# A change to a kernel

A Trainium2 kernel in Tile for eight cores. Each change is traced through the code before it is run; then its result is given, and at the end why.

## The reference

~~~python
import numpy as np
import jax
import jax.numpy as jnp
def _softmax(x, axis=-1):
    return jax.nn.softmax(x, axis=axis)
def _gelu(x):
    return jax.nn.gelu(x, approximate=True)
def _silu(x):
    return jax.nn.silu(x)
def _sigmoid(x):
    return jax.nn.sigmoid(x)
def _layernorm(x, axis=-1, eps=1e-05):
    m = jnp.mean(x, axis=axis, keepdims=True)
    v = jnp.var(x, axis=axis, keepdims=True)
    return (x - m) / jnp.sqrt(v + eps)
def _scatter_add(tgt, idx, src, axis=0):
    return tgt.at[idx].add(src)
def _segment_sum(src, seg, n):
    return jax.ops.segment_sum(src, seg, n)
kernel_name = 'mk_adaln_d1_jaxref_r8_9bf67d'
def setup_float32(seed: int=0):
    np.random.seed(seed)
    _w = jnp.asarray
    def _L0_attn_setup():
        import jax, jax.numpy as jnp
        import numpy as np
        DMODEL = 256
        HEADS = 16
        DHEAD = DMODEL // HEADS
        key = jax.random.key(0)
        ks = jax.random.split(key, 9)
        s = 0.02
        x = jax.random.normal(ks[0], (4, 256, DMODEL), dtype=jnp.float32)
        Wq = jax.random.normal(ks[1], (DMODEL, DMODEL), dtype=jnp.float32) * s
        bq = jax.random.normal(ks[2], (DMODEL,), dtype=jnp.float32) * s
        Wk = jax.random.normal(ks[3], (DMODEL, DMODEL), dtype=jnp.float32) * s
        bk = jax.random.normal(ks[4], (DMODEL,), dtype=jnp.float32) * s
        Wv = jax.random.normal(ks[5], (DMODEL, DMODEL), dtype=jnp.float32) * s
        bv = jax.random.normal(ks[6], (DMODEL,), dtype=jnp.float32) * s
        Wo = jax.random.normal(ks[7], (DMODEL, DMODEL), dtype=jnp.float32) * s
        bo = jax.random.normal(ks[8], (DMODEL,), dtype=jnp.float32) * s
        return {'x': x, 'Wq': Wq, 'bq': bq, 'Wk': Wk, 'bk': bk, 'Wv': Wv, 'bv': bv, 'Wo': Wo, 'bo': bo}
    _L0_attn_in = _L0_attn_setup()
    def _L0_ffn_setup():
        import jax, jax.numpy as jnp
        import numpy as np
        NUM_EXPERTS = 8
        TOP_K = 2
        EMB = 256
        MLP = 512
        B, S = (4, 128)
        key = jax.random.key(0)
        ks = jax.random.split(key, 5)
        scale_x = 1.0
        return {'x': jax.random.normal(ks[0], (B, S, EMB), dtype=jnp.float32), 'gate_kernel': jax.random.normal(ks[1], (EMB, NUM_EXPERTS), dtype=jnp.float32) / np.sqrt(EMB), 'w0_kernel': jax.random.normal(ks[2], (NUM_EXPERTS, EMB, MLP), dtype=jnp.float32) / np.sqrt(EMB), 'w1_kernel': jax.random.normal(ks[3], (NUM_EXPERTS, EMB, MLP), dtype=jnp.float32) / np.sqrt(EMB), 'wo_kernel': jax.random.normal(ks[4], (NUM_EXPERTS, MLP, EMB), dtype=jnp.float32) / np.sqrt(MLP)}
    _L0_ffn_in = _L0_ffn_setup()
    _L0_c = _w((lambda *s: np.random.randn(*s).astype(np.float32) * 0.05)(4, 256))
    _L0_wmod = _w((lambda *s: np.random.randn(*s).astype(np.float32) * 0.05)(256, 6 * 256) * 256 ** (-0.5))
    _d = {'L0_attn_x': _L0_attn_in['x'], 'L0_attn_Wq': _L0_attn_in['Wq'], 'L0_attn_bq': _L0_attn_in['bq'], 'L0_attn_Wk': _L0_attn_in['Wk'], 'L0_attn_bk': _L0_attn_in['bk'], 'L0_attn_Wv': _L0_attn_in['Wv'], 'L0_attn_bv': _L0_attn_in['bv'], 'L0_attn_Wo': _L0_attn_in['Wo'], 'L0_attn_bo': _L0_attn_in['bo'], 'L0_ffn_gate_kernel': _L0_ffn_in['gate_kernel'], 'L0_ffn_w0_kernel': _L0_ffn_in['w0_kernel'], 'L0_ffn_w1_kernel': _L0_ffn_in['w1_kernel'], 'L0_ffn_wo_kernel': _L0_ffn_in['wo_kernel'], 'L0_c': _L0_c, 'L0_wmod': _L0_wmod}
    _x0 = _d['L0_attn_x']
    _d['L0_attn_x'] = jax.random.normal(jax.random.fold_in(jax.random.key(0), 1), (4, 256, 256), dtype=_x0.dtype)
    del _x0
    return _d
def reference_float32(L0_attn_x, L0_attn_Wq, L0_attn_bq, L0_attn_Wk, L0_attn_bk, L0_attn_Wv, L0_attn_bv, L0_attn_Wo, L0_attn_bo, L0_ffn_gate_kernel, L0_ffn_w0_kernel, L0_ffn_w1_kernel, L0_ffn_wo_kernel, L0_c, L0_wmod):
    def _L0_attn_ref(x, Wq, bq, Wk, bk, Wv, bv, Wo, bo):
        import jax, jax.numpy as jnp
        import numpy as np
        DMODEL = 256
        HEADS = 16
        DHEAD = DMODEL // HEADS
        b, l, _ = x.shape
        q = (x @ Wq + bq).reshape(b, l, HEADS, DHEAD)
        k = (x @ Wk + bk).reshape(b, l, HEADS, DHEAD)
        v = (x @ Wv + bv).reshape(b, l, HEADS, DHEAD)
        a = jnp.einsum('blhd,bLhd->bhlL', q, k) * (1.0 / DHEAD)
        a = jax.nn.softmax(a, axis=-1)
        prefinal = jnp.einsum('bhlL,bLhd->blhd', a, v)
        out = prefinal.reshape(b, l, HEADS * DHEAD) @ Wo + bo
        return out
    def _L0_ffn_ref(x, gate_kernel, w0_kernel, w1_kernel, wo_kernel):
        import jax, jax.numpy as jnp
        import numpy as np
        NUM_EXPERTS = 8
        TOP_K = 2
        EMB = 256
        MLP = 512
        B, S = (4, 128)
        gate_logits = jnp.einsum('bsd,de->bse', x, gate_kernel)
        top_k_weights, top_k_indices = jax.lax.top_k(gate_logits, TOP_K)
        top_k_weights = jax.nn.softmax(top_k_weights.astype(jnp.float32), axis=-1).astype(x.dtype)
        one_hot = jax.nn.one_hot(top_k_indices, NUM_EXPERTS, dtype=x.dtype)
        combine = jnp.einsum('bsk,bske->bse', top_k_weights, one_hot)
        h0 = jnp.einsum('bsd,edm->bsem', x, w0_kernel)
        h1 = jnp.einsum('bsd,edm->bsem', x, w1_kernel)
        inter = jax.nn.silu(h0) * h1
        out = jnp.einsum('bse,bsem,emd->bsd', combine, inter, wo_kernel)
        return out
    x = L0_attn_x
    mod = (_silu(L0_c) @ L0_wmod).reshape(L0_c.shape[0], 6, 1, -1)
    sa, ca, ga, sb, cb, gb = (mod[:, 0], mod[:, 1], mod[:, 2], mod[:, 3], mod[:, 4], mod[:, 5])
    ga = (2 * (ga >= 0) - 1) * jnp.maximum(jnp.abs(ga), 0.25)
    gb = (2 * (gb >= 0) - 1) * jnp.maximum(jnp.abs(gb), 0.25)
    h = _layernorm(x, axis=-1) * (1 + ca) + sa
    x = x + ga * _L0_attn_ref(h, L0_attn_Wq, L0_attn_bq, L0_attn_Wk, L0_attn_bk, L0_attn_Wv, L0_attn_bv, L0_attn_Wo, L0_attn_bo)
    h = _layernorm(x, axis=-1) * (1 + cb) + sb
    x = x + gb * _L0_ffn_ref(h, L0_ffn_gate_kernel, L0_ffn_w0_kernel, L0_ffn_w1_kernel, L0_ffn_wo_kernel)
    return x
_drawn_inputs = setup_float32
def setup_float32(seed=0):
    import zlib
    import numpy as np
    out = dict(_drawn_inputs(seed))
    spreads = {}
    factors = {'L0_attn_Wq': 8.0,
     'L0_attn_bq': 8.0,
     'L0_attn_Wk': 8.0,
     'L0_attn_bk': 8.0,
     'L0_attn_Wv': 8.0,
     'L0_attn_bv': 8.0,
     'L0_attn_Wo': 8.0,
     'L0_attn_bo': 7.72}
    for name, (base, spread) in spreads.items():
        noise = np.random.default_rng([zlib.crc32(name.encode()), seed]).standard_normal(out[name].shape)
        drawn = base * np.exp(spread * noise) if base else spread * noise
        out[name] = jnp.asarray(drawn.astype(out[name].dtype))
    for name, factor in factors.items():
        out[name] = (out[name] * factor).astype(out[name].dtype)
    return out
def setup_inputs():
    return {k: jnp.asarray(v).astype(jnp.bfloat16) for k, v in setup_float32(0).items()}
def reference(**inputs):
    out = reference_float32(**{k: v.astype(jnp.float32) for k, v in inputs.items()})
    return jax.tree.map(lambda v: v.astype(jnp.bfloat16), out)
~~~

## The kernel

This version passes the check below.

~~~python
import concourse.bass as bass
from concourse import mybir
from concourse.libnrt import (
    PhysicalAddress,
    get_dma_mask_from_physical,
    logical_to_physical_core_id,
)
AF = mybir.ActivationFunctionType
ALU = mybir.AluOpType
AX = mybir.AxisListType
ET = mybir.EngineType
BF = mybir.dt.bfloat16
F32 = mybir.dt.float32
N_EXPERTS = 8
N_DENSE = 2
CAP = 64
BANK = 2048
def input_shard_spec():
    batch = ("core_a", "core_b")
    return {"L0_attn_x": (batch, None, None), "L0_c": (batch, None)}
def kernel(tc, ins, outs):
    nc = tc.nc
    with (
        tc.sbuf_pool(name="sb", bufs=1) as sb,
        tc.psum_pool(name="ps", bufs=1) as ps,
        nc.allow_non_contiguous_dma(reason="bias and condition columns"),
        nc.allow_low_precision(reason="bf16 operands"),
    ):
        every = sb.tile([128, 8, 256], BF, name="every")
        with tc.manual_schedule(engines={ET.PE, ET.DVE, ET.Activation, ET.SP, ET.Pool}):
            mine, spid = compute(tc, nc, sb, ps, ins, outs)
        gather(tc, nc, every, mine, spid, outs[0])
def gather(tc, nc, every, mine, spid, out):
    with tc.collective(replica_groups=[list(range(8))], shared_outs=[every[:]], sems=1) as cc:
        (recv,) = cc.sems
        for arm in tc.SwitchCoreId([ET.Pool], n=256):
            rank = arm.logical % 8
            me = int(arm) % 128
            core = lambda r: logical_to_physical_core_id(arm.logical - rank + r, arm.node_id_4, trn_type="TRN2")
            if rank == 0:
                cc.wait_entry_barrier(synchronizes=[])
                total = sum(bin(get_dma_mask_from_physical(core(r), me)).count("1") for r in range(1, 8))
                cc.wait_inc(recv, total, acquire=[every[:]])
            else:
                pa = PhysicalAddress.from_phys(core(0))
                cc.remote_dma(
                    every[:, rank, :], mine[:], remote_sem=recv, pid=pa.pnc, routing_id=pa.rid,
                    dma_engine_mask=get_dma_mask_from_physical(me, core(0)),
                )
    o_view = out.rearrange("b (h p) d -> p (b h) d", p=128)
    nc.scalar.dma_start(out=o_view[:, 0, :], in_=mine[:])
    nc.sync.dma_start(out=o_view[:, 1:8, :], in_=every[:, 1:8, :], cond=spid == 0)
def rsqrt(dve, pool, out, var, tmp, mhalf):
    dve.tensor_scalar_add(tmp, var, 1e-5)
    pool.tensor_tensor(out, tmp, mhalf, op=ALU.pow)
def compute(tc, nc, sb, ps, ins, outs):
    pe, dve, act, pool = nc.tensor, nc.vector, nc.scalar, nc.gpsimd
    def bank(name, shape, b, dtype=F32):
        return ps.tile(shape, dtype, name=name, offset=b * BANK)
    def tile(name, shape, dtype=BF):
        return sb.tile(shape, dtype, name=name)
    x, c, wmod = ins["L0_attn_x"], ins["L0_c"], ins["L0_wmod"]
    x_sb = tile("x_sb", [128, 2, 256])
    nc.sync.dma_start(out=x_sb[:], in_=x[0].rearrange("(t p) d -> p t d", p=128))
    cT = tile("cT", [128, 2])
    act.dma_start(out=cT[:], in_=c[0].rearrange("(k p) -> p k", p=128))
    wm = tile("wm", [128, 2, 1536])
    wm_src = wmod.rearrange("(k p) n -> p k n", p=128)
    def load_mod(lo, hi):
        nc.sync.dma_start(out=wm[:, :, lo:hi], in_=wm_src[:, :, lo:hi])
    def load_w(name):
        t = tile("w" + name, [128, 2, 256])
        nc.sync.dma_start(out=t[:], in_=ins["L0_attn_W" + name].rearrange("(k p) n -> p k n", p=128))
        return t
    bpad = tile("bpad", [1, 2, 16, 32])
    brow = tile("brow", [1, 256])
    def load_bpad(i, name):
        nc.sync.dma_start(out=bpad[:, i, :, 0:16], in_=ins["L0_attn_b" + name].rearrange("(h j) -> h j", j=16).unsqueeze(0))
    warm = tile("warm", [128, 512])
    dve.memset(warm[:], 0.0)
    wq_pad = tile("wq_pad", [128, 2, 16, 32])
    wk_pad = tile("wk_pad", [128, 2, 16, 32])
    mpad = tile("mpad", [128, 4, 2, 4, 32])
    v_sb = tile("v_sb", [128, 2, 16, 17])
    one = tile("one", [1, 128])
    dve.memset(bpad[:, :, :, 16:32], 0.0)
    dve.memset(bpad[:, 1, :, 16:17], 1.0)
    dve.memset(one[:], 1.0)
    dve.memset(wk_pad[:], 0.0)
    dve.memset(wq_pad[:], 0.0)
    mhalf = tile("mhalf", [128, 2], F32)
    onef = tile("onef", [128, 1], F32)
    pool.memset(mhalf[:], -0.5)
    pool.memset(onef[:], 1.0)
    eps = tile("eps", [128, 1], F32)
    pool.memset(eps[:], 1e-5)
    ident = tile("ident", [128, 128])
    pool.memset(ident[:], 1.0)
    pool.affine_select(
        out=ident[:], in_=ident[:], compare_op=ALU.is_equal, fill=0.0, base=0,
        pattern=[[-1, 128]], channel_multiplier=1,
    )
    pool.memset(mpad[:], 0.0)
    pool.memset(v_sb[:, :, :, 16:17], 1.0)
    ppid = pe.partition_id()
    load_mod(0, 512)
    wk = load_w("k")
    wq = load_w("q")
    load_bpad(1, "k")
    load_bpad(0, "q")
    wv = load_w("v")
    load_mod(512, 768)
    load_mod(768, 1280)
    load_mod(1280, 1536)
    wo = load_w("o")
    nc.sync.dma_start(out=brow[:], in_=ins["L0_attn_bo"][:].unsqueeze(0))
    bvb = tile("bvb", [128, 2])
    nc.sync.dma_start(out=bvb[:], in_=ins["L0_attn_bv"].rearrange("(k p) -> p k", p=128))
    gate = tile("gate", [128, 2, 8])
    nc.sync.dma_start(out=gate[:], in_=ins["L0_ffn_gate_kernel"].rearrange("(k p) n -> p k n", p=128))
    w0s, w1s, wos = ([tile(f"{n}_{e}", [128, k, m]) for e in range(N_EXPERTS)] for n, k, m in (("w0", 2, 512), ("w1", 2, 512), ("wo", 4, 256)))
    def load_e(n, t, e):
        nc.sync.dma_start(out=t[e][:], in_=ins[f"L0_ffn_{n}_kernel"][e].rearrange("(k p) n -> p k n", p=128))
    for es in ((0,), (1,), (2, 3), (4, 5), (6, 7)):
        for e in es:
            load_e("w0", w0s, e)
            load_e("w1", w1s, e)
        for e in es:
            load_e("wo", wos, e)
    spid = nc.sync.partition_id()
    def warm_up(b, n, cols=512):
        w_ps = bank(f"warm_ps{b}", [128, 512], b)
        for _ in range(n):
            pe.matmul(w_ps[:, 0:cols], warm[:, 0:128], warm[:, 0:cols], start=True, stop=True)
    warm_up(7, 5)
    cth = tile("cth", [128, 2], F32)
    sc = tile("sc", [128, 2])
    act.activation(cth[:], cT[:], AF.Tanh, scale=0.5)
    st1 = tile("st1", [128, 2, 6], F32)
    mv1 = tile("mv1", [128, 2, 2], F32)
    ve1 = tile("ve1", [128, 2], F32)
    rs1 = tile("rs1", [128, 2], F32)
    dve.bn_stats(st1[:, 0, :], x_sb[:, 0, :])
    dve.bn_stats(st1[:, 1, :], x_sb[:, 1, :])
    dve.bn_aggr(mv1[:, 0, :], st1[:, 0, :])
    dve.bn_aggr(mv1[:, 1, :], st1[:, 1, :])
    dve.scalar_tensor_tensor(sc[:], cth[:], 1.0, cT[:], op0=ALU.add, op1=ALU.mult)
    rsqrt(dve, pool, rs1[:], mv1[:, :, 1], ve1[:], mhalf[:])
    xc = tile("xc", [128, 2, 256])
    dg = tile("dg", [128, 2, 128])
    dve.tensor_scalar(xc[:, 0, :], x_sb[:, 0, :], mv1[:, 0, 0:1], None, op0=ALU.subtract)
    dve.tensor_scalar(xc[:, 1, :], x_sb[:, 1, :], mv1[:, 1, 0:1], None, op0=ALU.subtract)
    for t in range(2):
        dve.tensor_scalar(dg[:, t, :], ident[:], rs1[:, t : t + 1], None, op0=ALU.mult)
    sc_bc = tile("sc_bc", [128, 2, 128])
    pool.tensor_copy(sc_bc[:], sc[:].unsqueeze(2).broadcast_to([128, 2, 128]))
    tri = tile("tri", [128, 128])
    slot = tile("slot", [128, CAP], F32)
    iota8 = tile("iota8", [128, 8], F32)
    pool.iota(iota8[:], pattern=[[1, 8]], base=0, channel_multiplier=0, allow_small_or_imprecise_dtypes=True)
    pool.memset(tri[:], 1.0)
    pool.affine_select(
        out=tri[:], in_=tri[:], compare_op=ALU.is_ge, fill=0.0, base=0, pattern=[[1, 128]], channel_multiplier=-1,
    )
    pool.iota(slot[:], pattern=[[1, CAP]], base=1, channel_multiplier=0, allow_small_or_imprecise_dtypes=True)
    pool.memset(slot[:, 20:], 1000.0)
    modT_ps = bank("modT_ps", [128, 12], 0)
    def mod_cols(dst, j0, j1):
        for j in range(j0, j1):
            for k in range(2):
                pe.matmul(dst[:, j - j0 : j - j0 + 1], wm[:, k, j * 128 : j * 128 + 128], sc[:, k : k + 1], start=k == 0, stop=k == 1)
    mod_cols(modT_ps, 0, 4)
    modT = tile("modT", [128, 4], F32)
    act.mul(modT[:, 0:2], modT_ps[:, 0:2], 0.5)
    act.activation(modT[:, 2:4], modT_ps[:, 2:4], AF.Identity, scale=0.5, bias=onef[:])
    dve.tensor_copy(wk_pad[:, :, :, 0:16], wk[:].rearrange("p k (h j) -> p k h j", j=16))
    dve.tensor_copy(wq_pad[:, :, :, 0:16], wq[:].rearrange("p k (h j) -> p k h j", j=16))
    warm_up(7, 1)
    warm_up(7, 1, 128)
    hT = tile("hT", [128, 2, 256])
    hT_ps = [bank(f"hT_ps{k}", [128, 256], 2 + k) for k in range(2)]
    for t in range(2):
        for k in (1, 0):
            pe.matmul(hT_ps[k][:, t * 128 : t * 128 + 128], xc[:, t, k * 128 : k * 128 + 128], dg[:, t, :], start=True, stop=True)
    act.activation(hT[:, 1, :], hT_ps[1][:], AF.Identity, scale=modT[:, 3:4], bias=modT[:, 1:2])
    dve.tensor_scalar(hT[:, 0, :], hT_ps[0][:], modT[:, 2:3], modT[:, 0:1], op0=ALU.mult, op1=ALU.add)
    own = bass.ds((ppid % 2) * 128, 128)
    q_ps = [bank(f"q_ps{u}", [128, 2, 128], 1 + 3 * u) for u in range(2)]
    k_ps = [bank(f"k_ps{ch}", [128, 256], b) for ch, b in enumerate((2, 3, 5, 6))]
    q_sb = tile("q_sb", [128, 4, 128])
    k_sb = tile("k_sb", [128, 4, 256])
    def head_cols(w, k, ch):
        return w[:, k, ch * 4 : ch * 4 + 4, :].rearrange("p h j -> p (h j)")
    def bias_row(b, ch):
        return bpad[:, b, ch * 4 : ch * 4 + 4, :].rearrange("o h j -> o (h j)")
    qkb = tile("qkb", [128, 2, 4], F32)
    for b in range(2):
        for ch in range(4):
            pe.matmul(modT_ps[:, 4 + 4 * b + ch : 5 + 4 * b + ch], bias_row(b, ch), one[:, 0:1], start=True, stop=True)
    dve.tensor_copy(qkb[:].rearrange("p b c -> p (b c)"), modT_ps[:, 4:12])
    pe.matmul(q_ps[0][:], warm[:, 0:128], warm[:, 0:256], start=True, stop=False, skip_group_check=True)
    for ch in range(2):
        pe.matmul(q_ps[0][:, ch, :], bias_row(0, ch), one[:, 0:128], start=False, stop=False, skip_group_check=True)
    graw = tile("graw", [128, 2, 256], F32)
    gs = tile("gs", [128, 2, 256], F32)
    gt = tile("gt", [128, 2, 256], F32)
    g = tile("g", [128, 2, 256], F32)
    wo_ga = tile("wo_ga", [128, 2, 256])
    bo_ga = tile("bo_ga", [1, 256])
    def gate_cols(g_ps, j):
        for k in range(2):
            pe.matmul(g_ps, sc_bc[:, k, :], wm[:, k, j * 256 : j * 256 + 256], start=k == 0, stop=k == 1)
    def clamp(i, parts):
        if 0 in parts:
            pool.tensor_scalar(gs[:, i, :], graw[:, i, :], 0.0, 0.5, op0=ALU.is_ge, op1=ALU.subtract)
            pool.tensor_mul(gt[:, i, :], graw[:, i, :], gs[:, i, :])
        if 1 in parts:
            pool.tensor_scalar(gt[:, i, :], gt[:, i, :], 0.125, 4.0, op0=ALU.max, op1=ALU.mult)
        if 2 in parts:
            pool.tensor_mul(g[:, i, :], gt[:, i, :], gs[:, i, :])
    def q_proj(u):
        for j in range(2):
            for k in (1, 0):
                pe.matmul(
                    q_ps[u][:, j, :], head_cols(wq_pad, k, 2 * u + j), hT[:, k, own],
                    start=u == 1 and k == 1, stop=k == 0, skip_group_check=u == 0,
                )
    def q_copy(u):
        if u == 0:
            act.copy(q_sb[:, 0:2, :], q_ps[0][:])
        else:
            for j in range(2):
                act.activation(q_sb[:, 2 + j, :], q_ps[1][:, j, :], AF.Identity, bias=qkb[:, 0, 2 + j : 3 + j])
    def k_proj(ch):
        for k in (1, 0):
            pe.matmul(k_ps[ch][:], head_cols(wk_pad, k, ch), hT[:, k, :], start=k == 1, stop=k == 0)
    def k_copy(ch):
        if ch % 2 == 0:
            dve.tensor_scalar_add(k_sb[:, ch, :], k_ps[ch][:], qkb[:, 1, ch : ch + 1])
        else:
            act.activation(k_sb[:, ch, :], k_ps[ch][:], AF.Identity, bias=qkb[:, 1, ch : ch + 1])
    q_proj(0)
    k_proj(0)
    k_proj(1)
    q_copy(0)
    k_copy(0)
    k_copy(1)
    q_proj(1)
    k_proj(2)
    q_copy(1)
    k_copy(2)
    s_ps = [bank(f"s_ps{i}", [128, 2, 2, 256], 2 * i) for i in range(2)]
    def scores(u, order=[(j, gr) for j in range(2) for gr in range(4)]):
        for j, gr in order:
            ch = 2 * u + j
            r = slice(32 * gr, 32 * gr + 32)
            pe.matmul(s_ps[2 * u + gr // 2][:, gr % 2, j, :], q_sb[r, ch, :], k_sb[r, ch, :], start=True, stop=True)
    scores(0, [(0, 0), (0, 1), (0, 2), (1, 0), (1, 1), (0, 3), (1, 2), (1, 3)])
    k_proj(3)
    k_copy(3)
    bvc = tile("bvc", [128, 2], F32)
    v_ps = bank("v_ps", [128, 2, 256], 4)
    for t in range(2):
        for k in range(2):
            pe.matmul(v_ps[:, t, :], hT[:, k, t * 128 : t * 128 + 128], wv[:, k, :], start=k == 0, stop=k == 1)
    act.copy(v_sb[:, :, :, 0:16], v_ps[:].rearrange("p t (h j) -> p t h j", j=16))
    g0_ps = bank("g0_ps", [128, 256], 7)
    gate_cols(g0_ps[:], 2)
    act.mul(graw[:, 0, :], g0_ps[:], 0.5)
    clamp(0, (0, 1, 2))
    pool.tensor_mul(wo_ga[:], wo[:], g[:, 0, :].unsqueeze(1).broadcast_to([128, 2, 256]))
    pool.tensor_mul(bo_ga[:], brow[:], g[0:1, 0, :])
    pool.tensor_copy(bvc[:], bvb[:])
    s_ps += [bank(f"s_ps{i}", [128, 2, 2, 256], 2 * i) for i in range(2, 4)]
    qm = tile("qm", [128, 4, 128])
    pT = tile("pT", [128, 4, 2, 2, 2, 128])
    att = tile("att", [128, 2, 128])
    attT = tile("attT", [128, 2, 128])
    rsum = tile("rsum", [128, 4, 2, 2], F32)
    def row_max(i):
        s = i % 2
        m_out = mpad[:, i, :, 2 * s : 2 * s + 2, 16].rearrange("p j g -> p g j")
        dve.tensor_reduce(m_out, s_ps[i][:], axis=AX.X, op=ALU.max, negate=True)
    qm_args = {}
    def shift(i):
        u, s = i // 2, i % 2
        m_ps = bank(f"m_ps{i}", [128, 2, 128], 2 * i)
        pe.matmul(m_ps[:], ident[:], q_sb[:, 2 * u : 2 * u + 2, :], start=True, stop=False, skip_group_check=True)
        for j in range(2):
            pe.matmul(m_ps[:, j, :], mpad[:, i, j].rearrange("p h j -> p (h j)"), ident[:], start=False, stop=True, skip_group_check=True)
        half = slice(64 * s, 64 * s + 64)
        qm_args[i] = qm[half, 2 * u : 2 * u + 2, :], m_ps[half]
    def shifted(i):
        u, s = i // 2, i % 2
        st = bank(f"st_ps{i}", [128, 2, 2, 2, 128], 2 * i)
        for j in range(2):
            ch = 2 * u + j
            for kc in range(2):
                for gg in range(2):
                    gr = 2 * s + gg
                    r = slice(32 * gr, 32 * gr + 32)
                    pe.matmul(st[:, gg, j, kc, :], k_sb[r, ch, kc * 128 : kc * 128 + 128], qm[r, ch, :], start=True, stop=True)
        return st
    def probs(i, st):
        act.activation(pT[:, i], st[:], AF.Exp, scale=1.0 / 16.0)
    o_ps = {}
    def weighted(i):
        u, s = i // 2, i % 2
        o_ps[i] = bank(f"o_ps{i}", [128, 2, 2, 17], 2 * i)
        for j in range(2):
            for gg in range(2):
                h = (2 * u + j) * 4 + 2 * s + gg
                for kc in range(2):
                    pe.matmul(o_ps[i][:, j, gg, :], pT[:, i, gg, j, kc, :], v_sb[:, kc, h, :], start=kc == 0, stop=kc == 1)
    def normalize(i):
        u, s = i // 2, i % 2
        dve.reciprocal(rsum[:, i], o_ps[i][:, :, :, 16])
        a = att[:, u, :].rearrange("p (j s g d) -> p j s g d", j=2, s=2, g=2)[:, :, s]
        dve.tensor_mul(a, o_ps[i][:, :, :, 0:16], rsum[:, i].unsqueeze(3).broadcast_to([128, 2, 2, 16]))
    t_ps = {}
    def att_bias(u):
        dve.tensor_scalar_add(attT[:, u, :], t_ps[u][:], bvc[:, u : u + 1])
    def att_transpose(u, bias=True):
        t_ps[u] = bank(f"t_ps{u}", [128, 128], 4 * u, BF)
        pe.transpose(t_ps[u][:], att[:, u, :], ident[:])
        if bias:
            att_bias(u)
    row_max(0)
    row_max(1)
    shift(0)
    act.copy(*qm_args[0])
    scores(1)
    row_max(2)
    row_max(3)
    s0 = shifted(0)
    act.activation(pT[:, 0, 0], s0[:, 0], AF.Exp, scale=1.0 / 16.0)
    shift(1)
    act.copy(*qm_args[1])
    warm_up(3, 2)
    act.activation(pT[:, 0, 1], s0[:, 1], AF.Exp, scale=1.0 / 16.0)
    s1 = shifted(1)
    shift(2)
    act.activation(pT[:, 1, 0], s1[:, 0], AF.Exp, scale=1.0 / 16.0)
    act.copy(*qm_args[2])
    act.activation(pT[:, 1, 1], s1[:, 1], AF.Exp, scale=1.0 / 16.0)
    weighted(0)
    warm_up(1, 1)
    shift(3)
    s2 = shifted(2)
    probs(2, s2)
    dve.tensor_copy(*qm_args[3])
    normalize(0)
    s3 = shifted(3)
    g1_ps = bank("g1_ps", [128, 256], 1)
    gate_cols(g1_ps[:], 5)
    x1 = bank("x1", [128, 256], 3)
    pe.matmul(x1[:], ident[:], x_sb[:, bass.ds(ppid % 2, 1), :].rearrange("p o d -> p (o d)"), start=True, stop=False)
    weighted(1)
    normalize(1)
    probs(3, s3)
    weighted(2)
    normalize(2)
    rows_ps = bank("rows_ps", [128, 2, 256], 5)
    gate_cols(rows_ps[:, 0, :], 4)
    weighted(3)
    att_transpose(0, False)
    gate_cols(rows_ps[:, 1, :], 3)
    pe.matmul(x1[:], one[:], bo_ga[:], start=False, stop=False)
    normalize(3)
    att_bias(0)
    att_transpose(1)
    pe.matmul(x1[:], attT[:, 0, :], wo_ga[:, 0, :], start=False, stop=False)
    pe.matmul(x1[:], attT[:, 1, :], wo_ga[:, 1, :], start=False, stop=True)
    act.mul(graw[:, 1, :], g1_ps[:], 0.5)
    sjunk = tile("sjunk", [128, 1], F32)
    act.activation(sjunk[:], onef[:], AF.Sqrt)
    scale2 = tile("scale2", [128, 256], F32)
    shift2 = tile("shift2", [128, 256], F32)
    shift_b = tile("shift_b", [1, 256])
    act.activation(scale2[:], rows_ps[:, 0, :], AF.Identity, scale=0.5, bias=onef[:])
    act.mul(shift_b[:], rows_ps[0:1, 1, :], 0.5)
    st2 = tile("st2", [128, 6], F32)
    mv2 = tile("mv2", [128, 2], F32)
    ve2 = tile("ve2", [128, 1], F32)
    rs2 = tile("rs2", [128, 1], F32)
    dve.bn_stats(st2[:], x1[:])
    dve.bn_aggr(mv2[:], st2[:])
    act.activation(ve2[:], mv2[:, 1:2], AF.Sqrt, bias=eps[:])
    act.mul(shift2[:], rows_ps[:, 1, :], 0.5)
    xc2 = tile("xc2", [128, 256])
    dg2 = tile("dg2", [128, 128])
    h2T = tile("h2T", [128, 2, 128])
    def center2(k):
        d = slice(k * 128, k * 128 + 128)
        dve.scalar_tensor_tensor(xc2[:, d], x1[:, d], mv2[:, 0:1], scale2[:, d], op0=ALU.subtract, op1=ALU.mult)
    center2(0)
    dve.reciprocal(rs2[:], ve2[:])
    center2(1)
    dve.tensor_scalar(dg2[:], ident[:], rs2[:], None, op0=ALU.mult)
    h2_ps = [bank(f"h2_ps{k}", [128, 128], 2 * k) for k in range(2)]
    def shift_row(dst, k, w):
        pe.matmul(dst, shift_b[:, k * 128 : k * 128 + 128], one[:, 0:w], start=True, stop=False, skip_group_check=True)
    warm_up(7, 4)
    for k in (1, 0):
        shift_row(h2_ps[k][:], k, 128)
    warm_up(7, 1)
    for k in (0, 1):
        pe.matmul(h2_ps[k][:], xc2[:, k * 128 : k * 128 + 128], dg2[:], start=False, stop=True, skip_group_check=True)
    act.copy(h2T[:, 1, :], h2_ps[1][:])
    dve.tensor_copy(h2T[:, 0, :], h2_ps[0][:])
    h2 = tile("h2", [128, 256])
    dve.scalar_tensor_tensor(h2[:], xc2[:], rs2[:], shift2[:], op0=ALU.mult, op1=ALU.add)
    junk = tile("junk", [128, 1], F32)
    act.activation(junk[:], onef[:], AF.Silu)
    x1_sb = tile("x1_sb", [128, 256], F32)
    gb = g[:, 1, :]
    clamp(1, (0, 1, 2))
    h_banks = ((4, 5), (6, 7))
    its = {}
    hs = {}
    def ffn_in(name, banks, parts, which=(0, 1), ms=range(4)):
        if name not in hs:
            hs[name] = [bank(f"{n}_{name}", [128, 4, 128], b) for n, b in zip(("h0", "h1"), banks)]
        for i in which:
            h, ws = hs[name][i], (w0s, w1s)[i]
            for e, src, cols in parts:
                for m in ms:
                    for k in range(2):
                        pe.matmul(h[:, m, cols], ws[e][:, k, m * 128 : m * 128 + 128], src[:, k, cols], start=k == 0, stop=k == 1)
    def gated(name):
        h0, h1 = hs[name]
        s0 = tile(f"s0_{name}", [128, 4, 128])
        its[name] = tile(f"it_{name}", [128, 4, 128])
        act.activation(s0[:], h0[:], AF.Silu)
        dve.tensor_mul(its[name][:], s0[:], h1[:])
    everyone = slice(0, 128)
    halves = (slice(0, CAP), slice(CAP, 2 * CAP))
    acc = tile("acc", [128, 256], F32)
    cw = tile("cw", [128, 8], F32)
    mine = tile("mine", [128, 256])
    def dense_in(e, *part):
        ffn_in(f"d{e}", h_banks[e % 2], [(e, h2T, everyone)], *part)
    def dense_out(e):
        y = bank(f"y_{e}", [128, 256], 2 * (e % 2))
        for m in range(4):
            pe.matmul(y[:], its[f"d{e}"][:, m, :], wos[e][:, m, :], start=m == 0, stop=m == 3)
        if e == 0:
            dve.tensor_scalar_mul(acc[:], y[:], cw[:, 0:1])
        else:
            dve.scalar_tensor_tensor(acc[:], y[:], cw[:, e : e + 1], acc[:], op0=ALU.mult, op1=ALU.add)
    l_ps = bank("l_ps", [128, 8], 1)[:]
    count_ps = bank("count_ps", [128, 16], 0)
    cum_ps, cnt_ps = count_ps[:, 0:8], count_ps[0:1, 8:16]
    top = tile("top", [128, 8], F32)
    idx = tile("idx", [128, 8], mybir.dt.uint32)
    idf = tile("idf", [128, 2], F32)
    dl = tile("dl", [128, 1], F32)
    th = tile("th", [128, 1], F32)
    w12 = tile("w12", [128, 2], F32)
    cw2 = tile("cw2", [128, 8], F32)
    mask = tile("mask", [128, 8])
    pos = tile("pos", [128, 8], F32)
    most = tile("most", [1, 1], F32)
    flag = tile("flag", [1, 1], mybir.dt.int32)
    def pair_of(p):
        e = N_DENSE + 2 * p
        return e, e + 1
    n_pairs = (N_EXPERTS - N_DENSE) // 2
    pick = [tile(f"pick_{p}", [128, 128]) for p in range(n_pairs)]
    xs = tile("xs", [128, n_pairs, 2, 128])
    putT = tile("putT", [128, n_pairs, 128])
    cwb = tile("cwb", [128, 8])
    cws = tile("cws", [128, n_pairs], F32)
    def pick_slots(eng, p):
        for e, cols in zip(pair_of(p), halves):
            eng.tensor_scalar(pick[p][:, cols], slot[:], pos[:, e : e + 1], None, op0=ALU.is_equal)
    def take(ps_):
        t_ps = bank(f"take_{ps_[0]}", [128, len(ps_), 2, 128], 1 if 0 in ps_ else 3)
        for i, p in enumerate(ps_):
            for k in range(2):
                pe.matmul(t_ps[:, i, k, :], h2[:, k * 128 : k * 128 + 128], pick[p][:], start=True, stop=True)
        act.copy(xs[:, ps_[0] : ps_[0] + len(ps_)], t_ps[:])
    def turn():
        for p in range(n_pairs):
            pe.matmul(turn_ps[:, p * 128 : p * 128 + 128], pick[p][:], ident[:], start=True, stop=True)
        act.copy(putT[:].rearrange("q p t -> q (p t)"), turn_ps[:, 0 : n_pairs * 128])
    def slot_weights():
        for p in range(n_pairs):
            for e, rows in zip(pair_of(p), halves):
                pe.matmul(cws_ps[rows, p : p + 1], pick[p][:, rows], cwb[:, e : e + 1], start=True, stop=True)
        dve.tensor_copy(cws[:], cws_ps[:])
    def pair_in(p):
        ffn_in(f"p{p}", h_banks[p % 2], [(e, xs[:, p], cols) for e, cols in zip(pair_of(p), halves)])
    ys = tile("ys", [128, n_pairs, 256])
    def pair_out(p, banks, n):
        for i, b in enumerate(banks):
            y = bank(f"yp_{p}_{i}", [128, n], b)
            d = slice(i * n, i * n + n)
            for m in range(4):
                for e, rows in zip(pair_of(p), halves):
                    pe.matmul(y[rows, :], its[f"p{p}"][:, m, rows], wos[e][:, m, d], start=m == 0, stop=m == 3)
            dve.scalar_tensor_tensor(ys[:, p, d], y[:], cws[:, p : p + 1], gb[:, d], op0=ALU.mult, op1=ALU.mult)
    def put(p, which=(0, 1)):
        for i in which:
            pe.matmul(
                mo[:, i, 0:128], putT[:, p, :], ys[:, p, i * 128 : i * 128 + 128],
                start=p == 0, stop=p == n_pairs - 1, skip_group_check=True,
            )
    def overflow():
        over = tile("over", [128, 8], F32)
        acc2 = tile("acc2", [128, 256], F32)
        dve.tensor_scalar(over[:], pos[:], 20.0, None, op0=ALU.is_gt)
        dve.tensor_mul(over[:], over[:], cw[:])
        dve.memset(acc2[:], 0.0)
        for e in range(N_DENSE, N_EXPERTS):
            ffn_in(f"o{e}", h_banks[0], [(e, h2T, everyone)])
            gated(f"o{e}")
            y = bank(f"yo_{e}", [128, 256], 0)
            for m in range(4):
                pe.matmul(y[:], its[f"o{e}"][:, m, :], wos[e][:, m, :], start=m == 0, stop=m == 3)
            dve.scalar_tensor_tensor(acc2[:], y[:], over[:, e : e + 1], acc2[:], op0=ALU.mult, op1=ALU.add)
        dve.tensor_mul(acc2[:], acc2[:], gb)
        dve.tensor_add(acc[:], acc[:], acc2[:])
    for k in range(2):
        pe.matmul(l_ps, h2T[:, k, :], gate[:, k, :], start=k == 0, stop=k == 1)
    dve.max(top[:], l_ps)
    dve.tensor_scalar(mask[:], l_ps, top[:, 1:2], None, op0=ALU.is_ge)
    dense_in(0, (0,))
    dense_in(0, (1,), range(1))
    pe.matmul(cum_ps, tri[:], mask[:], start=True, stop=True)
    pe.matmul(cnt_ps, tri[:, 127:128], mask[:], start=True, stop=True)
    dense_in(0, (1,), range(1, 4))
    dve.max_index(idx[:], top[:], l_ps)
    dve.tensor_sub(dl[:], top[:, 0:1], top[:, 1:2])
    dve.tensor_copy(idf[:], idx[:, 0:2])
    dve.tensor_mul(pos[:], cum_ps, mask[:])
    pick_slots(dve, 0)
    for p in range(1, n_pairs):
        pick_slots(pool, p)
    dve.tensor_reduce(most[:], cnt_ps[:, N_DENSE:], axis=AX.X, op=ALU.max)
    gated("d0")
    act.activation(th[:], dl[:], AF.Tanh, scale=0.5)
    dense_in(1, (0,))
    take((0,))
    dense_in(1, (1,))
    dve.tensor_scalar(w12[:, 0:1], th[:], 0.5, 0.5, op0=ALU.mult, op1=ALU.add)
    dve.tensor_scalar(w12[:, 1:2], th[:], -0.5, 0.5, op0=ALU.mult, op1=ALU.add)
    dve.tensor_copy(flag[:], most[:])
    dve.tensor_scalar(cw[:], iota8[:], idf[:, 0:1], w12[:, 0:1], op0=ALU.is_equal, op1=ALU.mult)
    gated("d1")
    act.copy(x1_sb[:], x1[:])
    dve.tensor_scalar(cw2[:], iota8[:], idf[:, 1:2], w12[:, 1:2], op0=ALU.is_equal, op1=ALU.mult)
    dve.tensor_add(cw[:], cw[:], cw2[:])
    dve.tensor_copy(cwb[:], cw[:])
    pair_in(0)
    gated("p0")
    take((1, 2))
    dense_out(0)
    turn_ps = bank("turn_ps", [128, n_pairs * 128], 1)
    turn()
    dense_out(1)
    cws_ps = bank("cws_ps", [128, n_pairs], 3)
    slot_weights()
    pool.tensor_mul(acc[:], acc[:], gb)
    pool.tensor_add(acc[:], acc[:], x1_sb[:])
    pair_in(1)
    gated("p1")
    pair_in(2)
    gated("p2")
    pair_out(0, (0,), 256)
    mo = bank("mo", [128, 2, 512], 2)
    pair_out(1, (1,), 256)
    pair_out(2, (6, 7), 128)
    put(0)
    put(1)
    most_rv = nc.values_load(
        flag[0:1, 0:1], engines=(ET.PE, ET.DVE, ET.Activation), min_val=0, max_val=128,
        skip_runtime_bounds_check_because="a count of the tokens of one expert",
    )
    put(2)
    with tc.If(most_rv > 20):
        overflow()
    dve.tensor_add(mine[:].rearrange("p (i d) -> p i d", i=2), mo[:, :, 0:128], acc[:].rearrange("p (i d) -> p i d", i=2))
    return mine, spid
~~~

## The check

Each version is built for the chip and then run in the instruction-level simulator with its race detector on. The run must end, and the outputs must be finite and agree with the reference within bounds. A version can fail by a data race, a semaphore race, a deadlock, NaN or inf, wrong values, a read of memory that it has not written, or a refusal by the build. The simulator fills memory that was never written with NaN and refuses most reads of bytes that still belong to an earlier tile. Tile gives a tile its slot at its first write; tiles of one tag take their slots in the order in which the code first writes them, while other ready work may be reordered; a deadlock over slots is found when the kernel is built. The race detector takes semaphore waits and drains, with what follows from them, as order. Queue order serves between TensorE's matmuls and transposes, except in the row-tile case below; on another engine it does not order a compute instruction's write after an earlier compute instruction's read, whatever the distance. It also counts as data races, when nothing orders them, two engines on one PSUM bank and 32-partition quadrant, reads included; two matmuls from different row tiles of one tiling mode into one bank and quadrant; and two Pool instructions in which different Q7 cores both read or both write the same 16 partitions, the cores being counted from each operand's start partition. A wait on an engine's compute instruction covers its earlier compute instructions. Most reads of SBUF or PSUM bytes last written under another tensor's name are refused, padding included.

## Change 1, to the kernel above

~~~diff
--- before.py
+++ after.py
@@ -578,7 +578,7 @@
         skip_runtime_bounds_check_because="a count of the tokens of one expert",
     )
     put(2)
-    with tc.If(most_rv > 20):
+    with tc.If(most_rv > 128):
         overflow()
     dve.tensor_add(mine[:].rearrange("p (i d) -> p i d", i=2), mo[:, :, 0:128], acc[:].rearrange("p (i d) -> p i d", i=2))
     return mine, spid
~~~

### Trace

1. The diff has one hunk, one line: `with tc.If(most_rv > 20):` becomes `with tc.If(most_rv > 128):`. It touches the runtime condition around `overflow()`. No buffer, bank, tag, semaphore or shape is renamed or moved; the body with `over`, `acc2`, the `o{e}` tiles and `yo_{e}` stays traced.

2. What does the condition compare? `pe.matmul(cnt_ps, tri[:, 127:128], mask[:], ...)` sums the mask over 128 tokens. `tri` is kept where column minus partition is at least 0, so column 127 is all ones and each count is exact. `most` is the maximum of `cnt_ps[:, N_DENSE:]`, experts 2 to 7, and `flag` is its int32 copy. One expert can have at most 128 tokens, and `values_load` states `max_val=128`. So `most_rv > 128` is never true, and `overflow()` never runs.

3. Is `overflow()` then redundant, CAP being 64? `pool.iota(slot[:], pattern=[[1, CAP]], base=1, ...)` writes 1 to 64, but `pool.memset(slot[:, 20:], 1000.0)` replaces columns 20 to 63. The slots left are 1 to 20. `pick_slots` compares `slot` with `pos[:, e]`, where `pos` is the running count times the mask. A token with position 1 matches column 0; position 20 matches column 19; position 21 matches nothing, since 1000 exceeds 128. An unselected token has `pos` 0 and matches nothing either. So only 20 tokens per expert reach the picked path.

4. Who serves position 21 and up? `dve.tensor_scalar(over[:], pos[:], 20.0, None, op0=ALU.is_gt)` keeps exactly those, multiplies by `cw`, and adds each expert's output times `gb` into `acc`. These lines stand only inside `overflow()`. Dense experts 0 and 1 are computed for every token by `dense_out`. For experts 2 to 7 the positions past 20 therefore depend on the branch alone.

5. Do the given inputs exceed 20? Each core has 128 tokens (half a batch row of 256) with two experts each, 256 assignments over eight experts, 32 on average. To keep experts 2 to 7 at 20 or fewer, their sum would be at most 120, and experts 0 and 1 would have to take 136 together against an expected 64. The gate kernel is a random normal draw over layer-normalised rows, so such a skew on every core is very unlikely. Roughly 12 tokens per expert, about 72 assignments per core, lose their contribution.

6. How large is the loss? The reference clamps `gb` to at least 0.25 in magnitude. The hidden values h0 and h1 are about unit size, so silu(h0)*h1 is about 0.6 rms, and `wo` is scaled by 1/sqrt(512), so an expert's output is about 0.6 rms. With a routing weight around 0.5, a lost term is about 0.08 rms, with peaks near 0.3. The output is about 1.1 rms. Over all tokens this is an error near 5 percent, concentrated on the overflowing tokens, against bf16 rounding of well under 1 percent. The printed text does not give the bounds, so the size is an estimate, though a whole missing expert term is far above rounding.

7. Could the untaken branch leave something unwritten? `acc` is written by `dense_out(0)`, then `dense_out(1)`, then by Pool with `gb` and `x1_sb`, all before the branch; the overflow only updates it. The last `tensor_add` reads `acc` and `mo`. `mo[:, :, 0:128]` is written by `put(0)` to `put(2)`. Empty slots have zero `pick` columns, so `xs`, `its`, `cws` and `ys` are finite zeros there. No NaN and no unwritten read follows.

8. Could the change create a race or a hang? The three engines still load the same register and evaluate the same comparison, and Tile still orders the branch as a unit. The banks reused inside, 4, 5 and 0, keep their traced dependencies. An immediate of 128 is an ordinary comparison value; nothing in the code limits it to below `max_val`. This suspicion closes.

9. Weighing: steps 3 to 5 give a deterministic loss of routed contributions on every schedule, with finite results, and nothing earlier stops the run. The forecast is wrong values; the remaining doubt is how loose the bounds are.

Verdict before the run: it gives wrong values (chance of passing: 6 in 100).

### Result

The version gave wrong values.

~~~text
AssertionError: relative error 5.642847e-02 > 2e-2
assert 0.0564284679657473 < 0.02
~~~

## Trying a fix

Steps 3 to 5 found this: the 5.642847e-02 against 2e-2 is the terms past position 20. All 64 slot columns must be live. CAP bounds them, so the change's 128 would still lose positions 65 to 128; `over` and the branch must both start at CAP.

~~~diff
--- before.py
+++ after.py
@@ -164,5 +164,4 @@
     )
     pool.iota(slot[:], pattern=[[1, CAP]], base=1, channel_multiplier=0, allow_small_or_imprecise_dtypes=True)
-    pool.memset(slot[:, 20:], 1000.0)
     modT_ps = bank("modT_ps", [128, 12], 0)
     def mod_cols(dst, j0, j1):
@@ -510,5 +509,5 @@
         over = tile("over", [128, 8], F32)
         acc2 = tile("acc2", [128, 256], F32)
-        dve.tensor_scalar(over[:], pos[:], 20.0, None, op0=ALU.is_gt)
+        dve.tensor_scalar(over[:], pos[:], float(CAP), None, op0=ALU.is_gt)
         dve.tensor_mul(over[:], over[:], cw[:])
         dve.memset(acc2[:], 0.0)
@@ -579,5 +578,5 @@
     )
     put(2)
-    with tc.If(most_rv > 128):
+    with tc.If(most_rv > CAP):
         overflow()
     dve.tensor_add(mine[:].rearrange("p (i d) -> p i d", i=2), mo[:, :, 0:128], acc[:].rearrange("p (i d) -> p i d", i=2))
~~~

Positions 1 to 64 of each sparse expert now match a slot, and later ones go through `overflow()`, so each routed term is added once for any count. With about 32 tokens per expert the branch should stay untaken, as the change wanted. Shapes, banks and offsets stay; one Pool write disappears. The new risk is the bf16 rounding of `h2`, `cwb` and `ys` on more terms, which should stay below 2e-2. Chance of passing: 95 in 100.

The patched version passed the check.

The run confirms that the patched version stays within 2e-2; it was not run on a chip, and the result does not show whether `overflow()` ran. The patch cures the fault. It gives up the literal 128. "All 64 slot columns must be live" holds for a branch at CAP; fewer live columns would do if `over` and the branch began where they end. The three hunks were tested together, so none is proven alone.

## Why change 1 failed

The rule comes from the code: the branch threshold must not exceed the number of usable slots, and `over` must begin exactly where they end; a lower branch threshold would only run the body needlessly. Before the change, `most_rv > 20` agreed with the memset and with `over`. The same arithmetic would lose the same terms on a chip.

The trace in hindsight. The forecast was right. Steps 2 to 5 decided it. Step 5 rests on a likelihood argument about the random gate, and step 6 on an estimate; its "error near 5 percent" fits the reported error. The failing run settled the bound, and the passing one, with the slots and both thresholds moved to CAP, bears out that the lost terms were those past position 20. Step 8's view that no race or hang comes first agrees with both runs.

To carry over. When a fallback's threshold is changed, check it against the capacity that the fast path really has, here the 20 live entries of `slot` rather than CAP, and against the largest value the tested count can take.
